# A change to a kernel

A Trainium2 kernel in Tile for eight cores. Each change is traced through the code before it is run; then its result is given, and at the end why.

## The inputs

From the reference program:

~~~python
kernel_name = 'mk_xattn_ffn_d1_seqx_r4_418a57'
~~~

The reference program's inputs, by name, type and shape, before any split over the cores:

~~~text
x: bfloat16 [16, 256, 512]
ctx_2048: bfloat16 [16, 256, 512]
L0_ffn_w_gate: bfloat16 [2048, 512]
L0_ffn_w_up: bfloat16 [2048, 512]
L0_ffn_w_down: bfloat16 [512, 2048]
~~~

## The kernel

This version passes the check below. Lines that stand in the diff are not repeated here, as marked.

~~~python
from contextlib import ExitStack
from concourse import bass, mybir
from concourse.libnrt import (
    PhysicalAddress,
    get_dma_mask_from_physical,
    logical_to_physical_core_id,
)
from concourse.masks import make_identity
AF = mybir.ActivationFunctionType
AL = mybir.AluOpType
AX = mybir.AxisListType
BF = mybir.dt.bfloat16
F32 = mybir.dt.float32
I32 = mybir.dt.int32
POOL = mybir.EngineType.Pool
SP = mybir.EngineType.SP
PE = mybir.EngineType.PE
ACT = mybir.EngineType.Activation
DVE = mybir.EngineType.DVE
D = 512
HEADS = 16
HD = 32
SCALE = HD ** -0.5
EPS = 1e-5
K2_LIMIT = (80.0 / (SCALE * 512.0 ** 0.5)) ** 2
def input_shard_spec():
    a = ("core_a", "core_b", "hbm")
    return {
        "x": (a, None, None),
        "ctx_2048": (a, None, None),
        "L0_ffn_w_gate": (a, None),
        "L0_ffn_w_up": (a, None),
        "L0_ffn_w_down": (None, a),
    }
def kernel(tc, ins, outs):
    nc = tc.nc
    x, ctx = ins["x"], ins["ctx_2048"]
    wg, wu, wd = ins["L0_ffn_w_gate"], ins["L0_ffn_w_up"], ins["L0_ffn_w_down"]
    out = outs[0]
    groups = [list(range(8))]
    with (
        tc.sbuf_pool(name="const", bufs=1) as cp,
        tc.sbuf_pool(name="work", bufs=2) as wp,
        tc.psum_pool(name="small", bufs=2) as ps,
        ExitStack() as opened,
    ):
        xa = cp.tile([128, 2, 2, D], BF, name="xa")
        xs = [xa[:, :, b, :] for b in range(2)]
        cs = [cp.tile([128, 2, D], BF, name=f"cs{b}") for b in range(2)]
        wgs = cp.tile([128, 2, D], BF, name="wgs")
        wus = cp.tile([128, 2, D], BF, name="wus")
# ... lines 52 to 72 stand in the diff
            out=tri[:], in_=tri[:], pattern=[[1, 128]], compare_op=AL.is_ge,
            fill=0.0, base=0, channel_multiplier=-1,
        )
        qTa = cp.tile([128, 8, 256], BF, name="qTa")
        kTa = cp.tile([128, 8, 256], BF, name="kTa")
# ... lines 78 to 90 stand in the diff
        def stats(ag, src):
# ... lines 92 to 129 stand in the diff
            )
        def transpose(p, src, t):
            for k in range(4):
                nc.tensor.transpose(
# ... lines 134 to 142 stand in the diff
        nc.gpsimd.memset(ones[:], 0.0)
        for h in range(4):
# ... lines 145 to 173 stand in the diff
            p = pool.tile([128, 1024], BF, name="tpw", tag="sm")
            for j in range(8):
                if i < 2:
                    src = (wgs, wus)[j // 4][:, i, (j % 4) * 128 : (j % 4 + 1) * 128]
                else:
                    src = wds[:, j % 4, (j // 4) * 128 : (j // 4 + 1) * 128]
                nc.tensor.transpose(p[:, j * 128 : (j + 1) * 128], src, ident[:])
            return p
        x1a = cp.tile([128, 2, 2, D], F32, name="x1a")
        x1 = [x1a[:, c % 2, c // 2, :] for c in range(4)]
        nT = cp.tile([128, 4, 512], BF, name="nT")
        hid = cp.tile([128, 16, 512], BF, name="hid")
        def by_head(ap):
            return ap.rearrange("p (g h d) -> p h g d", h=4, d=HD)
        def scores(pb, c, u):
            b, t = divmod(c, 2)
            st = pb.tile([128, 2, 4, 128], F32, name="stt", tag="sc")
            for s in range(2):
                h, kb = (2 * u + s, 0) if t == 0 else (u, s)
                r = slice(32 * h, 32 * h + 32)
# ... lines 194 to 208 stand in the diff
                out=ap, in0=ap, in1=tri[:].unsqueeze(1).to_broadcast([128, 4, 128]), op=AL.mult
            )
        def mask_pool(ap):
            nc.gpsimd.affine_select(
                out=ap, in_=ap, pattern=[[0, 4], [1, 128]], compare_op=AL.is_ge,
                fill=0.0, base=0, channel_multiplier=-1,
            )
        def masks(c, pt):
            if c % 2 == 0:
                mask_dve(pt[:, 0])
            mask_pool(pt[:, 1])
        def weighted(c, u, pt):
            b, t = divmod(c, 2)
            n = 2 - t
            po = ps.tile([128, n, 4, HD + 1], F32, name="po", tag="sm")
            for s in range(2):
                for g in range(4):
                    h = 2 * u + s if t == 0 else u
                    nc.tensor.matmul(
                        po[:, s * (1 - t), g, :], lhsT=pt[:, s, g, :],
                        rhs=va[b][:, s * t, 4 * g + h, :],
                        start=t == 0 or s == 0, stop=t == 0 or s == 1,
                    )
            return po
        def weighted_t1(c, u, pt):
            b = c // 2
            po = ps.tile([128, 1, 4, HD + 1], F32, name="po", tag="sm")
            for g in range(4):
                for s in range(2):
                    nc.tensor.matmul(
                        po[:, 0, g, :], lhsT=pt[:, s, g, :], rhs=va[b][:, s, 4 * g + u, :],
                        start=s == 0, stop=s == 1,
                    )
            return po
        def divided(c, po):
            n = 2 - c % 2
            rc = wp.tile([128, n, 4], F32, name="rc", tag="rc")
            nc.vector.reciprocal(out=rc[:], in_=po[:, :, :, HD])
            o = wp.tile([128, n, 4, HD], F32, name="o", tag="o", bufs=4)
            nc.vector.tensor_tensor(
                out=o[:], in0=po[:, :, :, 0:HD],
                in1=rc[:].unsqueeze(3).to_broadcast([128, n, 4, HD]), op=AL.mult,
            )
            return o
        def add_input(c, u, o, eng):
            b, t = divmod(c, 2)
            n = 2 - t
            h0 = 2 * u if t == 0 else u
            eng.tensor_tensor(
                out=by_head(x1[c][:])[:, h0 : h0 + n], in0=by_head(xs[b][:, t, :])[:, h0 : h0 + n],
                in1=o[:], op=AL.add,
            )
        def attended(c, u, po, eng):
            add_input(c, u, divided(c, po), eng)
        def ln2_out(c, ag, rs):
            xn2 = wp.tile([128, D], BF, name="xn2", tag="xn2")
            normalize(xn2[:], x1[c][:], ag, rs)
            return xn2
        def ln2_transpose(c, xn2, pool=ps):
            p = pool.tile([128, 4, 128], BF, name="tp2", tag="sm")
            transpose(p, xn2, 0)
            return p
        def group_matmuls(pool, c0, n, j0, nh):
            q = slice(c0, c0 + n)
            gu = pool.tile([128, 2, nh, n], F32, name="gu", tag="gu")
            for hh in range(nh):
                i, r = divmod(j0 + hh, 8)
                for w in range(2):
                    for k in range(4):
                        nc.tensor.matmul(
                            gu[:, w, hh, :],
                            lhsT=eg[i][:, r, w * 512 + k * 128 : w * 512 + (k + 1) * 128],
                            rhs=nT[:, k, q], start=k == 0, stop=k == 3,
                        )
            return gu
        def consume(gu, c0, n, j0, nh, spare=False):
            q = slice(c0, c0 + n)
            th = wp.tile([128, nh, n], F32, name="th", tag="th", bufs=4)
            nc.scalar.activation(out=th[:], in_=gu[:, 0], func=AF.Tanh, scale=0.5)
            if spare:
                p = wp.tile([128, nh, n], F32, name="p", tag="p", bufs=4)
                nc.scalar.copy(out=p[:], in_=gu[:, 1])
            t2 = wp.tile([128, nh, n], F32, name="t2", tag="t2", bufs=4)
            nc.vector.scalar_tensor_tensor(
                out=t2[:], in0=th[:], scalar=1.0, in1=gu[:, 0], op0=AL.add, op1=AL.mult
            )
            o = hid[:, j0 : j0 + nh, q]
            if spare:
                nc.gpsimd.tensor_tensor(out=o, in0=t2[:], in1=p[:], op=AL.mult)
            else:
                nc.vector.tensor_tensor(out=o, in0=t2[:], in1=gu[:, 1], op=AL.mult)
        def group(pool, c0, n, j0, nh, spare=False):
            consume(group_matmuls(pool, c0, n, j0, nh), c0, n, j0, nh, spare)
        def attend_with_row_max(bg, t, h):
            n = 128 * (t + 1)
            s = lg.tile([128, 256], F32, name="s", tag="gu")
            if h == 0:
                rows, keys = slice(0, HD), kTa[0:HD, bass.ds(bg, 1), 0:n]
            else:
                rows, keys = slice(0, 128), kda[:, h - 1, bass.ds(bg, 1), 0:n]
            nc.tensor.matmul(
                s[:, 0:n], lhsT=qTa[rows, bass.ds(bg, 1), t * 128 : (t + 1) * 128],
                rhs=keys, start=True, stop=True,
            )
            sm = wp.tile([128, 256], F32, name="sm_", tag="sm_")
            nc.vector.tensor_copy(out=sm[:, 0:n], in_=s[:, 0:n])
            nc.gpsimd.affine_select(
                out=sm[:, n - 128 : n], in_=sm[:, n - 128 : n], pattern=[[-1, 128]],
                compare_op=AL.is_ge, fill=-3.0e38, base=0, channel_multiplier=1,
            )
            m = wp.tile([128, 1], F32, name="m", tag="m")
            nc.vector.tensor_reduce(out=m[:], in_=sm[:, 0:n], axis=AX.X, op=AL.max)
            nc.vector.tensor_scalar(
                out=sm[:, 0:n], in0=sm[:, 0:n], scalar1=m[:], scalar2=None, op0=AL.subtract
            )
            e = wp.tile([128, 256], BF, name="e", tag="e")
            z = wp.tile([128, 1], F32, name="z", tag="z")
            nc.scalar.activation(
                out=e[:, 0:n], in_=sm[:, 0:n], func=AF.Exp, scale=SCALE, accum_out=z[:]
            )
            nc.vector.reciprocal(out=z[:], in_=z[:])
            et = ps.tile([128, 2, 128], BF, name="et", tag="sm")
            for j in range(t + 1):
                nc.tensor.transpose(et[:, j, :], e[:, j * 128 : (j + 1) * 128], ident[:])
            es = wp.tile([128, 2, 128], BF, name="es", tag="es")
            nc.vector.tensor_copy(out=es[:, 0 : t + 1, :], in_=et[:, 0 : t + 1, :])
            po = ps.tile([128, HD], F32, name="po2", tag="sm")
            for j in range(t + 1):
                nc.tensor.matmul(
                    po[:], lhsT=es[:, j, :], rhs=vaa[:, j, bass.ds(4 * bg + h, 1), 0:HD],
                    start=j == 0, stop=j == t,
                )
            hs = bass.ds(bg * 128 + h * HD, HD)
            nc.vector.scalar_tensor_tensor(
                out=x1a[:].rearrange("p t b d -> p t (b d)")[:, t, hs], in0=po[:], scalar=z[:],
                in1=xa[:].rearrange("p t b d -> p t (b d)")[:, t, hs], op0=AL.mult, op1=AL.add,
            )
        def second_layernorm(b, t):
            rows = x1a[:, t, bass.ds(b, 1), :].rearrange("p b d -> p (b d)")
# ... lines 348 to 354 stand in the diff
            nc.vector.tensor_copy(out=nT[:, :, bass.ds(b * 256 + t * 128, 128)], in_=tp[:])
        def hidden_again(r, c0, i):
            q = slice(c0, c0 + 256)
            gu = lg.tile([128, 2, 256], F32, name="gu", tag="gu")
            for w in range(2):
                for k in range(4):
                    nc.tensor.matmul(
                        gu[:, w, :],
                        lhsT=eg[i][:, bass.ds(r, 1), w * 512 + k * 128 : w * 512 + (k + 1) * 128],
                        rhs=nT[:, k, q], start=k == 0, stop=k == 3,
                    )
            th = wp.tile([128, 256], F32, name="th", tag="th", bufs=4)
            nc.scalar.activation(out=th[:], in_=gu[:, 0], func=AF.Tanh, scale=0.5)
            t2 = wp.tile([128, 256], F32, name="t2", tag="t2", bufs=4)
            nc.vector.scalar_tensor_tensor(
                out=t2[:], in0=th[:], scalar=1.0, in1=gu[:, 0], op0=AL.add, op1=AL.mult
            )
# ... lines 372 to 399 stand in the diff
        def part_stats(c, u):
            nc.vector.bn_stats(
# ... lines 402 to 489 stand in the diff
        for i in range(2):
            cc.wait_inc(cc.sems[i], 16, acquire=[eg[i][:]])
        rest = (
# ... lines 493 to 531 stand in the diff
            if 0 <= n - 3:
                c, u = units[n - 3]
                attended(c, u, pos[n - 3], nc.vector)
                if c == 2:
                    part_stats(2, u)
# ... lines 537 to 586 stand in the diff
                        attend_with_row_max(bg, t, h)
            with tc.For_i(0, 2) as b:
                for t in range(2):
                    second_layernorm(b, t)
            with tc.For_i(0, 8) as r:
                for c0 in (0, 256):
                    for i in range(2):
                        hidden_again(r, c0, i)
        o4 = out[:, :, :].rearrange("(r b) (t p) d -> p r (b t) d", p=128, b=2)
        pieces = [(0, 0, D), (1, 0, D), (2, 0, D), (3, 0, 256), (3, 256, D)]
        ys = [cp.tile([128, hi - lo], BF, name=f"ys{n}") for n, (_, lo, hi) in enumerate(pieces)]
        gs = [cp.tile([128, 7, hi - lo], BF, name=f"gs{n}") for n, (_, lo, hi) in enumerate(pieces)]
        with tc.collective(
            replica_groups=groups, shared_outs=[g[:] for g in gs], sems=len(pieces)
        ) as cc:
            for n, (c, lo, hi) in enumerate(pieces):
                py = ps.tile([128, hi - lo], F32, name="py", tag="sm")
                for j in range(16):
                    i, r = divmod(j, 8)
                    nc.tensor.matmul(
                        py[:], lhsT=hid[:, j, c * 128 : (c + 1) * 128],
                        rhs=eg[2][:, r, i * 512 + lo : i * 512 + hi], start=j == 0, stop=j == 15,
                    )
                nc.vector.tensor_tensor(out=ys[n][:], in0=py[:], in1=x1[c][:, lo:hi], op=AL.add)
                for arm in tc.SwitchCoreId([POOL, SP], n=128):
                    me = arm.logical % 8
                    root = logical_to_physical_core_id(arm.logical - me, arm.node_id_4)
                    if me == 0:
                        cc.wait_entry_barrier(synchronizes=[gs[n][:]])
                        landed = sum(
                            bin(
                                get_dma_mask_from_physical(
                                    logical_to_physical_core_id(arm.logical + r, arm.node_id_4), root
                                )
                            ).count("1")
                            for r in range(1, 8)
                        )
                        cc.wait_inc(cc.sems[n], landed, acquire=[gs[n][:]])
                        nc.sync.dma_start(out=o4[:, 0, c, lo:hi], in_=ys[n][:])
                        nc.sync.dma_start(out=o4[:, 1:8, c, lo:hi], in_=gs[n][:])
                    else:
                        pa = PhysicalAddress.from_phys(root, node_id=arm.node_id_4)
                        cc.remote_dma(
                            gs[n][:, me - 1, :], ys[n][:], remote_sem=cc.sems[n],
                            pid=pa.pnc, routing_id=pa.rid,
                            dma_engine_mask=get_dma_mask_from_physical(arm.pa.phys, root),
                        )
        by_hand.__exit__(None, None, None)
~~~

## The check

Each version is built for the chip and then run in the instruction-level simulator with its race detector on. The run must end, and the outputs must be finite and agree with the reference within bounds. A version can fail by a data race, a semaphore race, a deadlock, NaN or inf, wrong values, a read of memory that it has not written, or a refusal by the build. The simulator fills memory that was never written with NaN and refuses most reads of bytes that still belong to an earlier tile. Tile gives a tile its slot at its first write; tiles of one tag take their slots in the order in which the code first writes them, while other ready work may be reordered; a deadlock over slots is found when the kernel is built.

## Change 1, to the kernel above

~~~diff
--- before.py
+++ after.py
@@ -52,21 +52,21 @@
         wds = cp.tile([128, 4, 256], BF, name="wds")
         nc.sync.dma_start(out=xs[0][:, 0, :], in_=x[0, 0:128, :])
         nc.scalar.dma_start(out=xs[0][:, 1, :], in_=x[0, 128:256, :])
+        nc.sync.dma_start(out=cs[0][:, 0, :], in_=ctx[0, 0:128, :])
+        nc.scalar.dma_start(out=cs[0][:, 1, :], in_=ctx[0, 128:256, :])
         nc.sync.dma_start(out=wgs[:, 0, :], in_=wg[0:128, :])
         nc.scalar.dma_start(out=wus[:, 0, :], in_=wu[0:128, :])
-        nc.sync.dma_start(out=cs[0][:], in_=ctx[0].rearrange("(t p) d -> p t d", p=128))
-        nc.sync.dma_start(out=xs[1][:], in_=x[1].rearrange("(t p) d -> p t d", p=128))
-        nc.sync.dma_start(out=wgs[:, 1, :], in_=wg[128:256, :])
-        nc.sync.dma_start(out=wus[:, 1, :], in_=wu[128:256, :])
-        nc.sync.dma_start(out=cs[1][:], in_=ctx[1].rearrange("(t p) d -> p t d", p=128))
-        nc.sync.dma_start(out=wds[:], in_=wd[:, :].rearrange("(t p) h -> p t h", p=128))
+        def later_loads():
+            nc.scalar.dma_start(out=wgs[:, 1, :], in_=wg[128:256, :])
+            nc.scalar.dma_start(out=wus[:, 1, :], in_=wu[128:256, :])
+            nc.scalar.dma_start(out=xs[1][:], in_=x[1].rearrange("(t p) d -> p t d", p=128))
+            nc.scalar.dma_start(out=cs[1][:], in_=ctx[1].rearrange("(t p) d -> p t d", p=128))
+            nc.scalar.dma_start(out=wds[:], in_=wd[:, :].rearrange("(t p) h -> p t h", p=128))
         by_hand = tc.manual_schedule(engines={PE, ACT, DVE, POOL})
         by_hand.__enter__()
-        nc.scalar.preload_act_table_set("natural_log_exp_and_others")
+        nc.scalar.preload_act_table_set("exp_and_others")
         ident = cp.tile([128, 128], BF, name="ident")
         make_identity(nc, ident[:])
-        eps = cp.tile([128, 1], F32, name="eps")
-        nc.gpsimd.memset(eps[:], EPS)
         tri = cp.tile([128, 128], BF, name="tri")
         nc.gpsimd.memset(tri[:], 1.0)
         nc.gpsimd.affine_select(
@@ -78,13 +78,10 @@
         qT = [qTa[:, 4 * b : 4 * b + 4, :] for b in range(2)]
         kT = [kTa[:, 4 * b : 4 * b + 4, :] for b in range(2)]
         kda = cp.tile([128, 3, 8, 256], BF, name="kda")
-        kd = [kda[:, :, 4 * b : 4 * b + 4, :] for b in range(2)]
         vaa = cp.tile([128, 2, 2 * HEADS, HD + 1], BF, name="vaa")
         va = [vaa[:, :, HEADS * b : HEADS * (b + 1), :] for b in range(2)]
-        nc.vector.memset(kd[0][:].bitcast(F32), 0.0)
         for b in range(2):
             nc.gpsimd.memset(va[b][:, :, :, HD : HD + 1], 1.0)
-        nc.gpsimd.memset(kd[1][:].bitcast(F32), 0.0)
         wm = ps.tile([128, 128], F32, name="wm", tag="sm")
         for _ in range(26):
             nc.tensor.matmul(wm[:], lhsT=ident[:], rhs=ident[:], start=True, stop=True)
@@ -92,38 +89,10 @@
             st = wp.tile([128, 6], F32, name="st", tag="st", bufs=4)
             nc.vector.bn_stats(out=st[:], in_=src)
             nc.vector.bn_aggr(out=ag, in_=st[:])
-        def rstd_act(rs, var):
-            nc.scalar.activation(out=rs, in_=var, func=AF.Ln, bias=eps[:])
-            nc.scalar.activation(out=rs, in_=rs, func=AF.Exp, scale=-0.5)
-        def rstd_steps(rs, var):
-            ve = wp.tile([128, 1], F32, name="ve", tag="ve")
-            hb = wp.tile([128, 1], I32, name="hb", tag="hb")
-            t = wp.tile([128, 1], F32, name="nt", tag="nt")
-            nc.vector.tensor_scalar(out=ve[:], in0=var, scalar1=EPS, scalar2=None, op0=AL.add)
-            yield
-            nc.vector.tensor_scalar(
-                out=hb[:], in0=ve[:].bitcast(I32), scalar1=1, scalar2=None,
-                op0=AL.logical_shift_right,
-            )
-            yield
-            nc.vector.tensor_scalar(
-                out=rs.bitcast(I32), in0=hb[:], scalar1=-1, scalar2=0x5F3759DF,
-                op0=AL.mult, op1=AL.add,
-            )
-            for _ in range(2):
-                yield
-                nc.vector.tensor_tensor(out=t[:], in0=rs, in1=rs, op=AL.mult)
-                yield
-                nc.vector.scalar_tensor_tensor(
-                    out=t[:], in0=t[:], scalar=-0.5, in1=ve[:], op0=AL.mult, op1=AL.mult
-                )
-                yield
-                nc.vector.scalar_tensor_tensor(
-                    out=rs, in0=t[:], scalar=1.5, in1=rs, op0=AL.add, op1=AL.mult
-                )
-        def rstd_dve(rs, var):
-            for _ in rstd_steps(rs, var):
-                pass
+        def rstd(rs, var):
+            nc.gpsimd.tensor_scalar(
+                out=rs, in0=var, scalar1=EPS, scalar2=-0.5, op0=AL.add, op1=AL.pow
+            )
         def normalize(dst, src, ag, rs):
             nc.vector.tensor_scalar(
                 out=dst, in0=src, scalar1=ag[:, 0:1], scalar2=rs, op0=AL.subtract, op1=AL.mult
@@ -134,9 +103,7 @@
                     p[:, k, t * 128 : (t + 1) * 128], src[:, k * 128 : (k + 1) * 128], ident[:]
                 )
         xn = [cp.tile([128, 2, D], BF, name=f"xn{b}") for b in range(2)]
-        k2 = [cp.tile([128, 1], F32, name=f"k2{b}") for b in range(2)]
-        esc = [cp.tile([128, 1], F32, name=f"esc{b}") for b in range(2)]
-        sq = [cp.tile([128, 4, 256], BF, name=f"sq{b}") for b in range(2)]
+        sq = cp.tile([128, 8, 256], BF, name="sq")
         kb = cp.tile([128, 128], BF, name="kb")
         nc.gpsimd.memset(kb[:], 0.0)
         ones = cp.tile([128, 4], BF, name="ones")
@@ -145,29 +112,16 @@
             nc.gpsimd.memset(ones[32 * h : 32 * h + 32, h : h + 1], 1.0)
         ag1 = [[cp.tile([128, 2], F32, name=f"ag{b}{t}") for t in range(2)] for b in range(2)]
         rs1 = [[cp.tile([128, 1], F32, name=f"rs{b}{t}") for t in range(2)] for b in range(2)]
-        def key_scale(b):
-            n2 = ps.tile([128, 2, 4, 4], F32, name="n2", tag="sm")
-            for t in range(2):
-                for g in range(4):
-                    nc.tensor.matmul(
-                        n2[:, t, g, :], lhsT=sq[b][:, g, t * 128 : (t + 1) * 128], rhs=ones[:],
-                        start=True, stop=True,
-                    )
-            nc.vector.tensor_reduce(
-                out=k2[b][:], in_=n2[:].rearrange("p t g h -> p (t g h)"), axis=AX.X, op=AL.max
-            )
-            nc.vector.tensor_scalar(
-                out=esc[b][:], in0=k2[b][:], scalar1=K2_LIMIT, scalar2=SCALE,
-                op0=AL.is_le, op1=AL.mult,
-            )
         def values(b):
             nc.gpsimd.tensor_copy(
                 out=va[b][:, :, :, 0:HD],
                 in_=cs[b][:].rearrange("p t (h d) -> p t h d", d=HD),
             )
-        def pad_keys(eng, b, h):
-            r = slice(32 * h, 32 * h + 32)
-            eng.tensor_copy(out=kd[b][r, h - 1, :, :], in_=kT[b][r, :, :])
+        def pad_keys():
+            nc.gpsimd.memset(kda[:].bitcast(F32), 0.0)
+            for h in range(1, 4):
+                r = slice(32 * h, 32 * h + 32)
+                nc.gpsimd.tensor_copy(out=kda[r, h - 1, :, :], in_=kTa[r, :, :])
         mg = [cp.tile([128, 1024], BF, name=f"mg{i}") for i in range(3)]
         eg = [cp.tile([128, 8, 1024], BF, name=f"eg{i}") for i in range(3)]
         def weight_piece(pool, i):
@@ -194,15 +148,12 @@
                 q = slice(t * 128, t * 128 + 128)
                 k = slice(kb * 128, kb * 128 + 128)
                 for g in range(4):
-                    if h == 0 or (b == 0 and t == 0):
-                        lhsT, rhs = kT[b][r, g, k], qT[b][r, g, q]
-                    else:
-                        lhsT, rhs = kd[b][:, h - 1, g, k], qT[b][:, g, q]
+                    lhsT, rhs = kT[b][r, g, k], qT[b][r, g, q]
                     nc.tensor.matmul(st[:, s, g, :], lhsT=lhsT, rhs=rhs, start=True, stop=True)
             return st
         def exps(c, st):
             pt = wp.tile([128, 2, 4, 128], BF, name="pt", tag="pt", bufs=4)
-            nc.scalar.activation(out=pt[:], in_=st[:], func=AF.Exp, scale=esc[c // 2][:])
+            nc.scalar.activation(out=pt[:], in_=st[:], func=AF.Exp, scale=SCALE)
             return pt
         def mask_dve(ap):
             nc.vector.tensor_tensor(
@@ -348,7 +299,7 @@
             ag = wp.tile([128, 2], F32, name="agl", tag="agl")
             rs = wp.tile([128, 1], F32, name="rsl", tag="rsl")
             stats(ag[:], rows)
-            rstd_dve(rs[:], ag[:, 1:2])
+            rstd(rs[:], ag[:, 1:2])
             xn2 = wp.tile([128, D], BF, name="xn2", tag="xn2")
             normalize(xn2[:], rows, ag, rs[:])
             tp = ln2_transpose(0, xn2)
@@ -372,28 +323,40 @@
             nc.vector.tensor_tensor(
                 out=hid[:, bass.ds(i * 8 + r, 1), q], in0=t2[:], in1=gu[:, 1], op=AL.mult
             )
+        def key_squares(b):
+            nc.scalar.activation(
+                out=sq[:, 4 * b : 4 * b + 4, :], in_=kT[b][:, :, :], func=AF.Square
+            )
         def beyond():
-            nc.vector.tensor_tensor(out=k2[0][:], in0=k2[0][:], in1=k2[1][:], op=AL.max)
+            n2 = ps.tile([128, 8, 2, 4], F32, name="n2", tag="sm")
+            for bg in range(8):
+                for t in range(2):
+                    nc.tensor.matmul(
+                        n2[:, bg, t, :], lhsT=sq[:, bg, t * 128 : (t + 1) * 128], rhs=ones[:],
+                        start=True, stop=True,
+                    )
+            k2 = wp.tile([128, 1], F32, name="k2", tag="k2")
+            nc.vector.tensor_reduce(
+                out=k2[:], in_=n2[:].rearrange("p g t h -> p (g t h)"), axis=AX.X, op=AL.max
+            )
             nc.vector.tensor_scalar(
-                out=kb[:, 0:1], in0=k2[0][:], scalar1=K2_LIMIT, scalar2=0.0,
-                op0=AL.is_gt, op1=AL.add,
-            )
+                out=kb[:, 0:1], in0=k2[:], scalar1=K2_LIMIT, scalar2=0.0, op0=AL.is_gt, op1=AL.add
+            )
+            yield
             fp = ps.tile([128, 128], BF, name="fp", tag="sm")
             nc.tensor.transpose(fp[:], kb[:], ident[:])
             fl = wp.tile([1, 1], F32, name="fl", tag="fl")
             nc.vector.tensor_reduce(out=fl[:], in_=fp[0:1, :], axis=AX.X, op=AL.max)
-            fi = cp.tile([1, 1], I32, name="fi")
             nc.vector.tensor_copy(out=fi[:], in_=fl[:])
-            return fi
+            yield
         early = ExitStack()
         pb = early.enter_context(tc.psum_pool(name="scores", bufs=2))
         pe = early.enter_context(tc.psum_pool(name="early", bufs=2))
-        by_cc = tc.collective(replica_groups=groups, shared_outs=[e[:] for e in eg], sems=3)
-        cc = by_cc.__enter__()
         def spread(i):
             cc.remote_dma_broadcast_einops(
                 eg[i][:], mg[i][:], remote_sem=cc.sems[i], repeat="R p f -> S p R f"
             )
+        fi = cp.tile([1, 1], I32, name="fi")
         ag2 = [cp.tile([128, 2], F32, name=f"ag2{c}") for c in range(4)]
         rs2 = [cp.tile([128, 1], F32, name=f"rs2{c}") for c in range(4)]
         st2 = [cp.tile([128, 2, 6], F32, name=f"st2{c}") for c in range(4)]
@@ -402,88 +365,80 @@
                 out=st2[c][:, u, :],
                 in_=x1[c][:].rearrange("p (g w) -> p g w", g=4)[:, :, 64 * u : 64 * u + 64],
             )
-        pk = pe.tile([128, 4, 256], BF, name="tp", tag="sm")
-        pq = pe.tile([128, 4, 256], BF, name="tp", tag="sm")
+        def second_norm(c):
+            nc.vector.bn_aggr(out=ag2[c][:], in_=st2[c][:])
+            rstd(rs2[c][:], ag2[c][:, 1:2])
+            return ln2_out(c, ag2[c], rs2[c][:])
+        def normed_columns(c, xn2, pool=ps):
+            tp = ln2_transpose(c, xn2, pool)
+            nc.vector.tensor_copy(out=nT[:, :, c * 128 : (c + 1) * 128], in_=tp[:])
+        def tile_transposed(pool, src):
+            p = pool.tile([128, 4, 128], BF, name="tp1", tag="sm")
+            transpose(p, src, 0)
+            return p
+        def first_norm(b, t):
+            stats(ag1[b][t][:], xs[b][:, t, :])
+            rstd(rs1[b][t][:], ag1[b][t][:, 1:2])
+            normalize(xn[b][:, t, :], xs[b][:, t, :], ag1[b][t], rs1[b][t][:])
+        half = [slice(0, 128), slice(128, 256)]
+        pk = tile_transposed(pe, cs[0][:, 0, :])
+        nc.scalar.copy(out=kT[0][:, :, half[0]], in_=pk[:])
+        first_norm(0, 0)
+        pq = tile_transposed(ps, xn[0][:, 0, :])
+        pk = tile_transposed(pe, cs[0][:, 1, :])
+        nc.scalar.copy(out=kT[0][:, :, half[1]], in_=pk[:])
+        stats(ag1[0][1][:], xs[0][:, 1, :])
+        nc.vector.tensor_copy(out=qT[0][:, :, half[0]], in_=pq[:])
+        rstd(rs1[0][1][:], ag1[0][1][:, 1:2])
+        normalize(xn[0][:, 1, :], xs[0][:, 1, :], ag1[0][1], rs1[0][1][:])
+        by_cc = tc.collective(replica_groups=groups, shared_outs=[e[:] for e in eg], sems=3)
+        cc = by_cc.__enter__()
         values(0)
-        w0 = weight_piece(ps, 0)
-        for t in range(2):
-            stats(ag1[0][t][:], xs[0][:, t, :])
-            rstd_act(rs1[0][t][:], ag1[0][t][:, 1:2])
-        for t in range(2):
-            normalize(xn[0][:, t, :], xs[0][:, t, :], ag1[0][t], rs1[0][t][:])
-        transpose(pq, xn[0][:, 0, :], 0)
-        for t in range(2):
-            transpose(pk, cs[0][:, t, :], t)
-        transpose(pq, xn[0][:, 1, :], 1)
+        st0 = scores(pb, 0, 0)
+        p00 = exps(0, st0)
+        w0 = weight_piece(pe, 0)
         nc.vector.tensor_copy(out=mg[0][:], in_=w0[:])
         spread(0)
-        nc.scalar.activation(out=sq[0][:], in_=pk[:], func=AF.Square)
-        nc.vector.tensor_copy(out=qT[0][:], in_=pq[:])
-        nc.vector.tensor_copy(out=kT[0][:], in_=pk[:])
-        key_scale(0)
-        pad_keys(nc.gpsimd, 0, 1)
-        pad_keys(nc.gpsimd, 0, 2)
-        st0 = scores(pb, 0, 0)
+        pq = tile_transposed(ps, xn[0][:, 1, :])
+        nc.vector.tensor_copy(out=qT[0][:, :, half[1]], in_=pq[:])
         st1 = scores(pb, 0, 1)
-        p00 = exps(0, st0)
-        vv = cp.tile([128, 3], F32, name="vv")
-        rv = cp.tile([128, 3], F32, name="rv")
-        w1 = weight_piece(pe, 1)
-        for t in range(2):
-            stats(ag1[1][t][:], xs[1][:, t, :])
-            nc.vector.tensor_copy(out=vv[:, t : t + 1], in_=ag1[1][t][:, 1:2])
-        pad_keys(nc.vector, 0, 3)
+        p01 = exps(0, st1)
         masks(0, p00)
-        p01 = exps(0, st1)
         stA = scores(pb, 1, 0)
-        nc.vector.tensor_copy(out=mg[1][:], in_=w1[:])
+        p10 = exps(1, stA)
+        later_loads()
+        po = weighted(0, 0, p00)
+        o0 = divided(0, po)
         masks(0, p01)
-        po = weighted(0, 0, p00)
-        spread(1)
-        p10 = exps(1, stA)
-        o0 = divided(0, po)
         add_input(0, 0, o0, nc.gpsimd)
+        stB = scores(pb, 1, 1)
+        p11 = exps(1, stB)
+        po = weighted(0, 1, p01)
+        o1 = divided(0, po)
         masks(1, p10)
-        stB = scores(pb, 1, 1)
-        po = weighted(0, 1, p01)
-        p11 = exps(1, stB)
-        o1 = divided(0, po)
+        part_stats(0, 0)
         add_input(0, 1, o1, nc.vector)
-        part_stats(0, 0)
         part_stats(0, 1)
-        nc.vector.bn_aggr(out=ag2[0][:], in_=st2[0][:])
+        xn2 = second_norm(0)
+        stC = scores(pb, 1, 2)
+        p12 = exps(1, stC)
+        po0 = weighted_t1(1, 0, p10)
         masks(1, p11)
-        stC = scores(pb, 1, 2)
-        pk = pe.tile([128, 4, 256], BF, name="tp", tag="sm")
-        for t in range(2):
-            transpose(pk, cs[1][:, t, :], t)
-        po0 = weighted_t1(1, 0, p10)
-        p12 = exps(1, stC)
-        nc.vector.tensor_copy(out=vv[:, 2:3], in_=ag2[0][:, 1:2])
-        rstd_act(rv[:], vv[:])
         o10 = divided(1, po0)
         add_input(1, 0, o10, nc.gpsimd)
+        normed_columns(0, xn2, pe)
+        stD = scores(pb, 1, 3)
+        p13 = exps(1, stD)
+        po1 = weighted_t1(1, 1, p11)
         masks(1, p12)
-        stD = scores(pb, 1, 3)
-        po1 = weighted_t1(1, 1, p11)
-        xn2 = ln2_out(0, ag2[0], rv[:, 2:3])
-        p13 = exps(1, stD)
         o11 = divided(1, po1)
-        tp = ln2_transpose(0, xn2, pe)
+        add_input(1, 1, o11, nc.gpsimd)
+        part_stats(1, 0)
         po2 = weighted_t1(1, 2, p12)
-        add_input(1, 1, o11, nc.gpsimd)
         masks(1, p13)
-        nc.vector.tensor_copy(out=nT[:, :, 0:128], in_=tp[:])
-        po3 = weighted_t1(1, 3, p13)
         o12 = divided(1, po2)
         add_input(1, 2, o12, nc.gpsimd)
-        nc.scalar.copy(out=kT[1][:], in_=pk[:])
-        nc.scalar.activation(out=sq[1][:], in_=kT[1][:], func=AF.Square)
-        part_stats(1, 0)
-        o13 = divided(1, po3)
-        add_input(1, 3, o13, nc.vector)
-        part_stats(1, 1)
-        nc.vector.bn_aggr(out=ag2[1][:], in_=st2[1][:])
+        po3 = weighted_t1(1, 3, p13)
         early.close()
         late = opened.enter_context(tc.psum_pool(name="late", bufs=1))
         lg = opened.enter_context(tc.psum_pool(name="gu", bufs=4))
@@ -493,39 +448,48 @@
             [(0, 128, j, 2) for j in (0, 2, 4, 6)]
             + [(128, 128, j, 2) for j in (0, 2, 4, 6)]
             + [(0, 256, j, 1) for j in range(8, 16)]
+            + [(256, 128, j, 2) for j in (0, 2, 4, 6)]
+            + [(384, 128, j, 2) for j in (0, 2, 4, 6)]
+            + [(256, 256, j, 1) for j in range(8, 16)]
         )
         rest.reverse()
-        def one_group():
-            group(lg, *rest.pop(), spare=True)
-        mm = group_matmuls
-        g0 = mm(lg, *rest[-1])
-        for h in range(1, 4):
-            pad_keys(nc.gpsimd, 1, h)
+        pending = []
+        def matmuls():
+            g = rest.pop()
+            pending.append((group_matmuls(lg, *g), *g))
+        def finish(spare=True):
+            consume(*pending.pop(0), spare)
+        def one_group(spare=True):
+            matmuls()
+            finish(spare)
+        o13 = divided(1, po3)
+        add_input(1, 3, o13, nc.vector)
+        part_stats(1, 1)
+        xn2 = second_norm(1)
+        one_group()
+        matmuls()
+        normed_columns(1, xn2)
+        finish()
+        w1 = weight_piece(ps, 1)
+        nc.vector.tensor_copy(out=mg[1][:], in_=w1[:])
+        spread(1)
+        for t in range(2):
+            first_norm(1, t)
         values(1)
-        rstd_act(rs2[1][:], ag2[1][:, 1:2])
-        nc.scalar.preload_act_table_set("exp_and_others")
-        xn2 = ln2_out(1, ag2[1], rs2[1][:])
-        for t in range(2):
-            normalize(xn[1][:, t, :], xs[1][:, t, :], ag1[1][t], rv[:, t : t + 1])
-        g1 = mm(lg, *rest[-2])
-        key_scale(1)
-        g2 = mm(lg, *rest[-3])
-        tp = ln2_transpose(1, xn2)
-        nc.vector.tensor_copy(out=nT[:, :, 128:256], in_=tp[:])
-        consume(g0, *rest.pop(), spare=True)
-        g3 = mm(lg, *rest[-3])
+        one_group()
+        matmuls()
         pq = ps.tile([128, 4, 256], BF, name="tp", tag="sm")
         for t in range(2):
             transpose(pq, xn[1][:, t, :], t)
-        nc.vector.tensor_copy(out=qT[1][:], in_=pq[:])
-        consume(g1, *rest.pop(), spare=True)
-        consume(g2, *rest.pop(), spare=True)
-        consume(g3, *rest.pop(), spare=True)
+        pk = ps.tile([128, 4, 256], BF, name="tp", tag="sm")
+        for t in range(2):
+            transpose(pk, cs[1][:, t, :], t)
+        nc.scalar.copy(out=kT[1][:, :, :], in_=pk[:])
+        nc.vector.tensor_copy(out=qT[1][:, :, :], in_=pq[:])
+        finish()
         one_group()
-        fi = beyond()
         units = [(2, 0), (2, 1), (3, 0), (3, 1), (3, 2), (3, 3)]
         pts, pos = {}, {}
-        steps = iter(())
         for n in range(len(units) + 3):
             if 0 <= n - 1 < len(units):
                 masks(units[n - 1][0], pts[n - 1])
@@ -537,50 +501,38 @@
                 elif u % 2:
                     part_stats(3, u // 2)
                 if (c, u) == (2, 1):
-                    nc.vector.bn_aggr(out=ag2[2][:], in_=st2[2][:])
-                    steps = rstd_steps(rs2[2][:], ag2[2][:, 1:2])
-                for _ in range(4):
-                    next(steps, None)
-                if (c, u) == (3, 3):
-                    xn2 = ln2_out(2, ag2[2], rs2[2][:])
+                    xn2 = second_norm(2)
+                if (c, u) == (3, 1):
+                    normed_columns(2, xn2)
             if n < len(units):
                 pts[n] = exps(units[n][0], scores(late, *units[n]))
             one_group()
             if 0 <= n - 2 < len(units):
                 c, u = units[n - 2]
                 pos[n - 2] = weighted(c, u, pts[n - 2]) if c == 2 else weighted_t1(c, u, pts[n - 2])
-        nc.vector.bn_aggr(out=ag2[3][:], in_=st2[3][:])
+        xn2 = second_norm(3)
         one_group()
-        tp = ln2_transpose(2, xn2)
-        nc.vector.tensor_copy(out=nT[:, :, 256:384], in_=tp[:])
-        steps = rstd_steps(rs2[3][:], ag2[3][:, 1:2])
-        for _ in range(5):
-            next(steps)
-        one_group()
-        for _ in steps:
-            pass
-        xn2 = ln2_out(3, ag2[3], rs2[3][:])
-        assert not rest
-        rest = (
-            [(256, 128, j, 2) for j in (0, 2, 4, 6)]
-            + [(384, 128, j, 2) for j in (0, 2, 4, 6)]
-            + [(256, 256, j, 1) for j in range(8, 16)]
-        )
-        rest.reverse()
-        group(lg, *rest.pop())
-        group(lg, *rest.pop())
-        tp = ln2_transpose(3, xn2)
-        nc.vector.tensor_copy(out=nT[:, :, 384:512], in_=tp[:])
-        group(lg, *rest.pop())
+        key_squares(0)
+        one_group(False)
+        normed_columns(3, xn2)
+        one_group(False)
         w2 = weight_piece(ps, 2)
         nc.scalar.mul(out=mg[2][:], in_=w2[:], mul=0.5)
         spread(2)
         cc.wait_inc(cc.sems[2], 16, acquire=[eg[2][:]])
         by_cc.__exit__(None, None, None)
+        key_squares(1)
+        one_group(False)
+        one_group(False)
+        flagged = beyond()
+        next(flagged)
+        one_group(False)
+        next(flagged)
         while rest:
-            group(lg, *rest.pop())
+            one_group(False)
         flag = nc.values_load(fi[0:1, 0:1], min_val=0, max_val=1)
         with tc.If(flag):
+            pad_keys()
             with tc.For_i(0, 8) as bg:
                 for t in range(2):
                     for h in range(4):
~~~

### Trace

**1. Hunks in order.**
- Loads: `cs[0]` is split over two queues. `wgs`/`wus` row 1, `xs[1]`, `cs[1]` and `wds` move into `later_loads()` on the ACT queue. The table set becomes `exp_and_others`; `eps` goes.
- `kd` and its memsets go; `kda` stays.
- `rstd_act`/`rstd_steps` become `rstd`, one Pool `tensor_scalar` (add, then pow).
- `sq` becomes one tile; `k2`, `esc` and `key_scale` go; `pad_keys` fills all of `kda`.
- `scores` always uses 32-row operands; `exps` uses `SCALE`.
- `second_layernorm` uses `rstd`.
- `beyond` becomes a generator, the `fi` tile moves out of it; `key_squares` is new.
- The attention prologue is rebuilt; `by_cc` opens later; `spread(1)` leaves the prologue.
- `rest` holds 32 groups, with `pending`, `matmuls` and `finish`; `w1` and `spread(1)` now follow it.
- The unit loop and tail are rebuilt; `pad_keys()` enters the `If`.

**2. Late loads.** Is anything read before it is loaded? Weight piece 0 reads `wgs[:, 0]` and `wus[:, 0]`, loaded at the top. Weight piece 1, `first_norm(1, t)`, `values(1)` and the transposes of `cs[1]` stand after the call `later_loads()`. Piece 2 reads `wds` later still. The first reads follow their writes in the code, and Tile supplies the DMA waits.

**3. Activation table.** Exp, Tanh, Square, copies and one `nc.scalar.mul` remain; Ln is gone with `rstd_act`. The Trainium skill's ScalarE page puts exp and tanh together in `exp_and_others`, and a load precedes any function that needs another set. No wrong table follows.

**4. `rstd` on Pool.** Operands are `ag[:, 1:2]` and `rs`, both SBUF F32 [128, 1], so Pool's lack of a PSUM port is not touched. (var + EPS)^-0.5 is the right value. The Trainium skill does not say whether Pool takes pow; nothing printed refuses it.

**5. Row tiles in `scores`.** Can two row tiles write one PSUM bank? `st` is [128, 2, 4, 128] F32, 4096 bytes; each `s` covers 4×128×4 = 2048 bytes, one bank. For t = 0, u = 0: h = 0 goes to bank 0 and h = 1 to bank 1. For u = 1: h = 2 and h = 3, again one each. For t = 1, h = u for both `s`, so one row tile fills both banks. A reused slot waits for the Exp that read it. The index `st[:, s, g, :]` keeps differing row tiles apart.

**6. PSUM and slots.** Early: `ps` 2 banks, scores 2×2, `early` 2: 8. Later: `ps` 2, `late` 2, `lg` 4: 8. In `ps` the order is wm, pq, pq, po(0,0), po(0,1), po0, po1, po2, po3. po0 needs po(0,0) read by `divided`, emitted before; po2 needs o10, emitted before; po3 needs o11, emitted before. Then tp2 needs o12, `w1` needs o13, pq needs the copy of tp2, pk the copy of `w1`, all emitted earlier. In the unit loop at n = 6, `attended` frees unit 3 before `normed_columns(2)`, and `weighted` for unit 4 comes after. `pt` has four slots: p12 reuses p00 after `weighted(0, 0, p00)`, p13 reuses p01 after `weighted(0, 1, p01)`. No slot cycle shows.

**7. Group order.** Before the unit loop groups 1 to 5 are popped; group 5, the first on columns 128–255, follows `normed_columns(1, xn2)`. Nine loop trips give 6 to 14, then 15 and 16. Group 17, columns 256–383, follows `normed_columns(2, xn2)` at n = 6. Group 21, columns 384–511, stands after `normed_columns(3, xn2)`. All 32 are popped, the last by `while rest`. Group 9 is the first with j = 8, so the first read of `eg[1]` is at n = 3.

**8. Flag path.** Both halves of `sq` are written by `key_squares(0)` and `key_squares(1)` before `next(flagged)`. `n2` takes 8·2·4·4 = 256 bytes. The second `next` reaches the write of `fi`, ahead of `values_load`. `kda` is read only by `attend_with_row_max`, after `pad_keys()` in the `If`; each copy covers partitions 32h to 32h+31, which the memset wrote on the same Q7 cores. With the flag set, earlier exponents are no longer held down by `esc`, but below `K2_LIMIT` they stay bounded by 80.

**9. Weight semaphores.** Which sends precede which waits? The unchanged lines after `lg` is opened are
`for i in range(2):`
`cc.wait_inc(cc.sems[i], 16, acquire=[eg[i][:]])`
Formerly `spread(0)` and `spread(1)` both stood in the prologue above them. Now only `spread(0)` does.
- Trip i = 0: sems[0] is raised by every core's `spread(0)`, sent before the loop. It reaches 16 and the wait passes.
- Trip i = 1: the wait wants 16 on sems[1]. The only raiser is `spread(1)`, with `remote_sem=cc.sems[i]`. In the new text it stands after `one_group()`, `matmuls()`, `normed_columns(1, xn2)`, `finish()`, the transposes of `w1` and the copy into `mg[1]`.

**10. Does another core break that circle?** All eight cores run the same order outside `SwitchCoreId`, so each waits for the other cores' `spread(1)` before its own. No core is ahead to send first.

**11. Does the wait hold up the send?** The engine of `wait_inc` is not printed; the only hint is that its use near the end lies in arms for `[POOL, SP]`. `by_hand` keeps Pool in written order. If the wait sits on Pool, everything after it there stops, including `rstd` of `second_norm(1)`, the `spare` multiply of the first group and, if it issues there, `spread(1)`. On SP, the send is held if it shares that queue; with the send on Pool it could still go out. The Trainium skill does not say which engine carries either call. What the lines do show is a wait written before its only raiser, on every core.

**12. Tail.** `spread(2)` still precedes `cc.wait_inc(cc.sems[2], ...)`, and the output collective is unchanged. The circle of step 9 touches sems[1] alone.

**13. Weighing.** Data order, banks, slots and group order hold as traced. The remaining fault is the wait for sems[1] ahead of `spread(1)`; where wait and send share an in-order queue, it blocks every core before any value is compared. The forecast is a deadlock, with real doubt because the carrying engines are not printed.

Verdict before the run: it deadlocks (chance of passing: 42 in 100).

### Result

The version was refused by the build.

~~~text
AssertionError: tensor_scalar on nc.gpsimd: op0=add and op1=pow must each be one of bypass, add, subtract, mult, max, min, is_equal, is_gt, is_ge, is_le, is_lt, the Pool engine's TENSOR_SCALAR op set (neuron-cc: NCC_IXCG966 "Instruction engine check failed (Pool)"; a bit-vector op pair is a Vector-engine-only form there, NCC_IBIR766). not_equal and the bit-vector ops run on nc.vector.tensor_scalar; divide, pow, mod and abs_max on neither engine's tensor_scalar
~~~

## Trying a fix

The message names `tensor_scalar on nc.gpsimd` with `op0=add` and `op1=pow`. Only `rstd` matches, with `op0=AL.add, op1=AL.pow`. Change 1 puts it in place of `rstd_act` and `rstd_steps`, and `first_norm`, `second_norm` and `second_layernorm` all reach it. Add is in Pool's printed set; pow is not, and the message says that pow runs on neither engine's `tensor_scalar`, so moving the call to `nc.vector` cures nothing. A repair has to supply (var + EPS)^-0.5 without pow in a `tensor_scalar`; Ln would need another table set than the `exp_and_others` that the change loads. The removed seed by shift and `0x5F3759DF` with two Newton rounds does that. The shift is a bit-vector op, which the message sends to Vector, so the chain stands there. Mending `rstd` itself serves every caller; no other printed line uses pow.

~~~diff
--- before.py
+++ after.py
@@ -91,7 +91,24 @@
             nc.vector.bn_aggr(out=ag, in_=st[:])
         def rstd(rs, var):
-            nc.gpsimd.tensor_scalar(
-                out=rs, in0=var, scalar1=EPS, scalar2=-0.5, op0=AL.add, op1=AL.pow
-            )
+            ve = wp.tile([128, 1], F32, name="ve", tag="ve")
+            hb = wp.tile([128, 1], I32, name="hb", tag="hb")
+            nt = wp.tile([128, 1], F32, name="nt", tag="nt")
+            nc.vector.tensor_scalar(out=ve[:], in0=var, scalar1=EPS, scalar2=None, op0=AL.add)
+            nc.vector.tensor_scalar(
+                out=hb[:], in0=ve[:].bitcast(I32), scalar1=1, scalar2=None,
+                op0=AL.logical_shift_right,
+            )
+            nc.vector.tensor_scalar(
+                out=rs.bitcast(I32), in0=hb[:], scalar1=-1, scalar2=0x5F3759DF,
+                op0=AL.mult, op1=AL.add,
+            )
+            for _ in range(2):
+                nc.vector.tensor_tensor(out=nt[:], in0=rs, in1=rs, op=AL.mult)
+                nc.vector.scalar_tensor_tensor(
+                    out=nt[:], in0=nt[:], scalar=-0.5, in1=ve[:], op0=AL.mult, op1=AL.mult
+                )
+                nc.vector.scalar_tensor_tensor(
+                    out=rs, in0=nt[:], scalar=1.5, in1=rs, op0=AL.add, op1=AL.mult
+                )
         def normalize(dst, src, ag, rs):
             nc.vector.tensor_scalar(
~~~

The nine Vector instructions per call are those that the passing kernel used, so the build should accept them and the values should agree. Three tags of [128, 1] tiles return, at a few bytes each, and every use stands on Vector in written order. The refusal may have hidden another fault: `spread(1)` now follows the declared wait on `sems[1]`, which holds no engine but acquires `eg[1]`. If the send counts as a local write there, the version deadlocks. Chance of passing: 66 in 100.

The patched version deadlocked.

~~~text
concourse.bass_interp.DeadlockException: Deadlock detected!
 Core 2 deadlocked waiting for Sem116 (DVE_88), sem=104 is_ge 174 in instruction I-1414
 Core 2 deadlocked waiting for Sem102 (collective_1_88), sem=0 is_ge 16 in instruction I-8446
~~~

### A second try, on top of the first

The run shows the refusal gone; the first patch stands, and the fault feared in its forecast now shows. Two waits are stuck: Sem116 (`DVE_88`) at 104 of 174, and Sem102 (`collective_1_88`) at 0 of 16. Counting Vector instructions, the 174th is the copy into `fi`, for which `values_load` waits, and the 105th is `t2` of the seventh group. That tile reuses the third group's slot of four, so Pool has not done the third multiply. Between the second and third multiplies Pool's order holds `spread(1)`. Change 1 moved it below the loop that declares `cc.sems[1]` with `acquire=[eg[1][:]]`, so the send, an access to `eg[1]`, waits for the 16 that only such sends supply. A repair must declare that count after `spread(1)` and before the ninth group reads `eg[1]`.

~~~diff
--- before.py
+++ after.py
@@ -460,6 +460,5 @@
         late = opened.enter_context(tc.psum_pool(name="late", bufs=1))
         lg = opened.enter_context(tc.psum_pool(name="gu", bufs=4))
-        for i in range(2):
-            cc.wait_inc(cc.sems[i], 16, acquire=[eg[i][:]])
+        cc.wait_inc(cc.sems[0], 16, acquire=[eg[0][:]])
         rest = (
             [(0, 128, j, 2) for j in (0, 2, 4, 6)]
@@ -491,4 +490,5 @@
         nc.vector.tensor_copy(out=mg[1][:], in_=w1[:])
         spread(1)
+        cc.wait_inc(cc.sems[1], 16, acquire=[eg[1][:]])
         for t in range(2):
             first_norm(1, t)
~~~

Each send now stands before the declaration of its own count, as `spread(2)` already does, so no send waits for itself. Groups 1 to 8 read only `eg[0]`; the ninth, at n = 3 of the unit loop, is the first reader of `eg[1]` and follows the new line. No tile or bank is added. What remains is a race or wrong value later in the rebuilt tail, which the stop has hidden; steps 6 to 8 found none. Chance of passing: 85 in 100.

The patched version passed the check.

The run confirms that both faults are gone. It was a simulator run, not one on a chip, and it tested both patches together. They cure the faults. The first gives up the change's aim of one Pool `rstd`: each call now takes nine Vector instructions, as `rstd_dve` did, also where the kernel before the change used the two ACT instructions of `rstd_act`. The second only moves the declaration for `eg[1]`, and no printed reader stands between the old place and the new. No other printed place needs the same mend.

## Why change 1 failed

For the refusal, the deciding rule comes from the build's message: each operation of a Pool `tensor_scalar` must be in a listed set, and pow is in neither engine's. What protected these lines before was that `rstd_act` used Ln and Exp, and `rstd_steps` used a shift and Newton rounds on `nc.vector`.

The second fault has its own rule. `cc.wait_inc` on a `cc.sems` semaphore without `block_collective=True` executes nothing, but this core's later accesses to the acquired buffer wait for the count. The run of the first patch bears out that a broadcast into `eg[1]` is held as such an access. Before the change, both sends stood above the declarations.

On a chip. The build refuses this version, so no program exists and nothing reaches a chip.

The trace in hindsight. Step 4 stood on the right line and let it go: "nothing printed refuses it." A missing rule was taken as permission. The diff gave the warning: it deleted a hand-built inverse root and put in a Pool pow, an operation that the kernel before the change uses nowhere.

Step 9 found the order behind the deadlock, which showed once the refusal was gone. Steps 11 and 13 looked for its mechanism in the wrong place: the engine that carries `cc.wait_inc` does not matter, because the call only declares a count. What waits is the later send into `eg[1]`, through `acquire=[eg[1][:]]`. All cores run the same order, as step 10 says, so none sends first.

Step 8 is wrong that the `kda` copies use "the same Q7 cores" as the memset. Cores are counted from the operand's start partition, so a copy that starts at 32h uses the first two, while the memset of those partitions used others. What orders the pair is not shown; the patched version keeps it.

To carry over. When a change replaces a working computation with one fused Pool `tensor_scalar`, check each of its operations against the set that this instruction form accepts on that engine, and leave the point open when no rule has been found. When it moves a send, keep the send above the `cc.wait_inc` that acquires the buffer it writes, wherever the announced count includes the increments of that same send on the cores.
